# A change to a kernel

A Trainium2 kernel in raw Bass. Each change is traced through the code before it is run; then its result is given, and at the end why.

## The inputs

From the reference program:

~~~python
kernel_name = 'mk_decoder_postln_d1_seqx_r4_3c8a14'
~~~

The reference program's inputs, by name, type and shape:

~~~text
x: float32 [16, 128, 256]
ctx_1024: float32 [16, 128, 256]
L0_attn_wq: float32 [16, 256, 16]
L0_attn_bq: float32 [16, 1, 16]
L0_attn_wk: float32 [16, 256, 16]
L0_attn_bk: float32 [16, 1, 16]
L0_attn_wv: float32 [16, 256, 16]
L0_attn_bv: float32 [16, 1, 16]
L0_attn_wo: float32 [256, 256]
L0_attn_bo: float32 [256]
L0_xattn_w: float32 [256]
L0_xattn_u: float32 [256]
L0_ffn_Wg: float32 [8, 256]
L0_ffn_W1: float32 [8, 256, 1024]
L0_ffn_b1: float32 [8, 1024]
L0_ffn_W2: float32 [8, 1024, 256]
L0_ffn_b2: float32 [8, 256]
~~~

## The kernel

This version passes the check below. Parts that the changes do not touch are left out, as marked.

~~~python
import itertools
from contextlib import ExitStack
import concourse.bass as bass
from concourse import mybir
F32 = mybir.dt.float32
F32R = mybir.dt.float32r
F16 = mybir.dt.float16
BF16 = mybir.dt.bfloat16
ALU = mybir.AluOpType
ACT = mybir.ActivationFunctionType
AX_X = mybir.AxisListType.X
P = 128
EPS = 1e-5
def decoder_layer(nc, x, ctx_in, wq, wk, wv, wo, cols, bv, bo, wg, w1, b1, w2, b2, out):
    B, S, D = x.shape
    E, _, F = w1.shape
    H = 16
    DH = D // H
    C = D // P
    HC = H // C
    HQ = HC // 2
    FC = F // P
# ... lines 23 to 25 left out
    TOK = PAIR * S
    BOTH = 2 * TOK
    VW = DH + 1
# ... lines 29 to 32 left out
    assert S == P and C == 2 and DH == 16 and BOTH == 512 and NPAIR * PAIR == B
# ... lines 34 to 58 left out
    def splits(n, k):
        return [(n + d, i, q) for d, i, q in table(n).get(k, []) if n + d < VISITS and n + d not in KEPT]
    def loads(n, k):
        return [(n + d, i, q) for d, i, q in table(n).get(k, []) if n + d in KEPT]
# ... lines 63 to 86 left out
    with ExitStack() as ctx:
        def sb(name, shape, dt=F32):
            return ctx.enter_context(nc.sbuf_tensor(name, shape, dt))
        def sem(name):
            return ctx.enter_context(nc.semaphore(name))
        ident = sb("ident", [P, P])
        head_mask = sb("head_mask", [P, HC])
        parity = sb("parity", [P, 2])
        ramp = sb("ramp", [P, S])
        ones = sb("ones", [P, S])
# ... lines 97 to 103 left out
        decay = sb("decay", [P, 2, C])
        decay_row = sb("decay_row", [P, 2, C, S])
# ... lines 106 to 117 left out
        xt_hi = sb("xt_hi", [P, C, PAIR * S], F32R)
        xt_lo = sb("xt_lo", [P, C, PAIR * S], F32R)
        q_hi = sb("q_hi", [P, C, PAIR * S], F32R)
        q_lo = sb("q_lo", [P, C, PAIR * S], F32R)
        k_both = sb("k_both", [P, 2, C, PAIR * S])
        kd = sb("kd", [P, 2, C, 2, PAIR * S], F32R)
        v_all = sb("v_all", [P, PAIR, D])
        v_cat = sb("v_cat", [P, PAIR, H, 3 * VW], BF16)
        v_hi, v_mid, v_lo = (v_cat[:, :, :, i * VW:(i + 1) * VW] for i in range(3))
        pv_sum = sb("pv_sum", [P, 2, HC, VW])
        neg_max = sb("neg_max", [P, QUADS, HQ])
        probs = sb("probs", [P, 2, 2, HQ, S])
        pt_hi = sb("pt_hi", [P, 2, 2, HQ, S], F16)
        pt_lo = sb("pt_lo", [P, 2, 2, HQ, S], F16)
        inv_sum = sb("inv_sum", [P, UNITS, HC])
        att = sb("att", [P, PAIR, D])
# ... lines 134 to 139 stand in the diff
        rstd = sb("rstd", [P, 3, PAIR])
        ctx_t = sb("ctx_t", [P, C, PAIR, S])
        exp_k = sb("exp_k", [P, C, PAIR, S])
        exp_uk = sb("exp_uk", [P, C, PAIR, S])
        inc_a = sb("inc_a", [P, C, PAIR, S])
        inc_b = sb("inc_b", [P, C, PAIR, S])
        mix_all = sb("mix", [P, C, PAIR, S])
        x2_all = sb("x2", [P, 2, PAIR, D])
        x2t_hi = sb("x2t_hi", [P, C, 3, TOK], F32R)
        x2t_lo = sb("x2t_lo", [P, C, 3, TOK], F32R)
        logits = sb("logits", [P, PAIR, E])
        gate_all = sb("gate_all", [P, PAIR, 3, E], F32R)
        gate_t = sb("gate_t", [3 * E, TOK], F32R)
# ... lines 153 to 175 left out
        bank_two = [ctx.enter_context(nc.psum_tensor(f"bank{i}", [P, 2, 512], F32)) for i in range(2)]
        up_ps = [up_two[:, i] for i in range(2)]
        down_ps = [down_two[:, i] for i in range(2)]
        bank = [bank_two[i // 2][:, i % 2] for i in range(4)]
# ... lines 180 to 192 left out
        def by_chunk(t):
            return t.rearrange("p (c n) -> p c n", c=C)
# ... lines 195 to 207 left out
        decay_ready = sem("decay_ready")
        dve_setup = sem("dve_setup")
        decay_rows = sem("decay_rows")
# ... lines 211 to 221 left out
        q_ready = sem("q_ready")
        k_hi_ready = sem("k_hi_ready")
        k_rest_ready = sem("k_rest_ready")
        kd_ready = sem("kd_ready")
# ... lines 226 to 261 left out
        x2t_ps = sem("x2t_ps")
        x2t_hi_ready = sem("x2t_hi_ready")
        x2t_ready = sem("x2t_ready")
# ... lines 265 to 292 left out
        def first(p):
            return p == 0
        def direct(p):
            return p < DIRECT
        def second(p):
            return p == 1
        def head_banks(p):
            if second(p):
                return down_ps[0], down_ps[1], down_ps[0], up_ps[0]
            if first(p):
                return bank[0], bank[2], bank[1], up_ps[0]
            return bank[3], bank[2], bank[1], bank[3]
        def k_chunk(p, c):
            return (bank[2], down_ps[0])[c][:, 0:TOK] if first(p) else by_chunk(head_banks(p)[1])[:, c, :]
        def q_chunk(p, c):
# ... lines 308 to 313 stand in the diff
            return (down_ps[1], down_ps[1]) if first(b) else (bank[1], bank[3]) if second(b) else (bank[0], bank[0])
        def score_banks(p, u):
            if first(p) and u == 1:
                return up_two, down_two
            if second(p) and u < 2:
                return bank_two[1], down_two
            return bank_two
        def by_tile_head(t, half=0):
            return t[:, :, half * 2 * S:(half + 1) * 2 * S].rearrange("p b (a t) -> p b a t", a=2)
        def half(p, u):
            return u // 3 if first(p) else u % 2
        def turned(p, u):
            return (down_ps, up_ps, up_ps, bank[2:4])[u] if first(p) else bank[2:4] if u % 2 == 0 else bank[0:2]
        def value_bank(p, u):
            return (down_ps[0], down_ps[1], bank[0], bank[1])[u] if first(p) else bank[2 - 2 * (u % 2)]
# ... lines 329 to 332 left out
        def _(sp):
# ... lines 334 to 390 left out
            for n in range(VISITS):
                for k in range(len(ITEMS[n])):
# ... lines 393 to 399 left out
                    for p, s in steps(FIRST_ITEM[n] + k):
                        if s == X_BIAS and second(p):
                            load_x(p + 1)
                        if s == QK and p > 1 and p + 1 < NPAIR:
                            load_x(p + 1)
                        if s == WO and p + 1 < NPAIR:
# ... lines 406 to 412 left out
        def _(pe):
            def product(ps, hi, lo, rhs_hi, rhs_lo, first=True, last=True):
                nc.tensor.matmul(ps, hi, rhs_hi, start=first, stop=False)
                nc.tensor.matmul(ps, hi, rhs_lo, start=False, stop=False)
                return nc.tensor.matmul(ps, lo, rhs_hi, start=False, stop=last)
            def project(ps, which, c):
                for kc in range(C):
                    cols = slice(c * P, (c + 1) * P)
                    mm = product(ps, proj_hi[:, which, kc, cols], proj_lo[:, which, kc, cols],
                                 xt_hi[:, kc, :], xt_lo[:, kc, :], kc == 0, kc == C - 1)
                return mm
            def project_rows(ps, which, j, rows_hi, rows_lo):
                for kc in range(C):
                    rows = slice(j * S, (j + 1) * S)
                    mm = product(ps, rows_hi[:, kc, rows], rows_lo[:, kc, rows],
                                 proj_hi[:, which, kc, :], proj_lo[:, which, kc, :], kc == 0, kc == C - 1)
                return mm
            def turn(dst, src):
                for c in range(C):
                    for j in range(PAIR):
                        mm = nc.tensor.transpose(dst[:, c, j * S:(j + 1) * S], src[:, j, c * P:(c + 1) * P], ident[:])
                return mm
            def scores(p, u):
                c, j = divmod(u, PAIR)
                rows = slice(j * S, (j + 1) * S)
                if j == 0:
                    pe.wait_ge(kd_ready, C * p + c + 1)
                    pe.wait_ge(q_ready, chunk_done(p, c))
                if u == 2 and not first(p):
                    pe.wait_ge(att_ready, UNITS * p + 2)
                    if second(p - 1):
                        pe.wait_ge(x2_biased, p)
                if first(p) and u == 1:
                    pe.wait_ge(k_rest_ready, C)
                    pe.wait_ge(q_ready, C)
                    pe.wait_ge(v_step, 1)
                if first(p) and u == 2:
                    pe.wait_ge(probs_ready, 2)
                for last, (q, k) in enumerate(((q_hi, 0), (q_hi, 1), (q_lo, 0))):
                    for r in range(HC // 2):
                        at = slice(r * TWO, (r + 1) * TWO)
                        mm = nc.tensor.matmul(by_tile_head(score_banks(p, u)[r // 2], half(p, u))[:, r % 2], q[at, c, rows],
                                              kd[at, k, c, :, rows], start=last == 0, stop=last == 2)
                        if last == 2 and r % 2:
                            mm.then_inc(scores_ps, 1)
            def turn_probs(p, u):
                if first(p) and u == 0:
                    pe.wait_ge(probs_ready, 4)
                if first(p) and u == 2:
                    pe.wait_ge(pt_ready, 4)
                if first(p) and u == 3:
                    pe.wait_ge(probs_ready, QUADS)
                if not first(p) and u % 2 == 0:
                    if direct(p):
                        pe.wait_ge(probs_ready, QUADS * p + 2 * u + 4)
                    else:
                        pe.wait_ge(shifted, QUADS * (p - DIRECT) + 2 * u + 4)
                if second(p) and u == 1:
                    pe.wait_ge(route_step, 1)
                for i in range(2):
                    g = 2 * u + i
                    pe.wait_ge(probs_ready, QUADS * p + (g + 1))
                    for h in range(HQ):
                        mm = nc.tensor.transpose(by_head(turned(p, u)[i])[:, h, :], probs[:, u % 2, i, h, :], ident[:])
                    mm.then_inc(pt_ps, 1)
            def weigh_values(p, u):
# ... lines 479 to 481 left out
                if first(p) and u >= 2:
                    pe.wait_ge(probs_ready, QUADS)
                for i in range(2):
                    pe.wait_ge(pt_ready, QUADS * p + (2 * u + i + 1))
                    for h in range(HQ):
# ... lines 487 to 491 left out
                        mm = nc.tensor.matmul(ps[:, 0:2 * VW], lo, v_cat[:, j, head, 0:2 * VW], start=False, stop=True,
                                              skip_group_check=True)
                    mm.then_inc(pv_ps, 1)
            def attend(p, s):
                x_ps, k_bank, q_bank, v_bank = head_banks(p)
                if s == X:
                    pe.wait_ge(x_loaded, 16 * (p + 1))
                    if second(p):
# ... lines 500 to 502 left out
                    turn(by_chunk(x_ps), x_in).then_inc(xt_ps, 1)
                if s == QK:
# ... lines 505 to 509 left out
                    for i in range(2 * C):
                        which, c = ((1, 0)[i % 2], i // 2) if first(p) else ((1, 0)[i // C], i % C)
                        if first(p) and i < 2:
                            pe.wait_ge(proj_ready, i + 1)
                        project((q_chunk, k_chunk)[which](p, c), which, c).then_inc((q_ps, k_ps)[which], 1)
                if s == V:
                    if first(p):
# ... lines 517 to 519 left out
                if s == SCORES[0]:
                    if not first(p):
# ... lines 522 to 533 left out
                if s == ATT:
                    pe.wait_ge(att_ready, UNITS * (p + 1))
                    turn(by_chunk(bank[2]), att).then_inc(att_t_ps, 1)
                if s == WO:
                    if first(p):
                        pe.wait_ge(proj_ready, 4)
                    pe.wait_ge(att_t_ready, p + 1)
                    project_rows(by_tile(bank[3])[:, 0, :], 3, 0, att_hi, att_lo)
                    project_rows(by_tile(bank[3])[:, 1, :], 3, 1, att_hi, att_lo).then_inc(wo_ps, 1)
                if s == CTX:
                    pe.wait_ge(ctx_loaded, 16 * (p + 1))
                    turn(by_chunk(bank[1]), ctx_sb).then_inc(ctx_t_ps, 1)
                if s == Y1:
                    pe.wait_ge(y1_ready, p + 1)
                    turn(by_chunk(bank[0]), y1).then_inc(y1t_ps, 1)
                if s == BACK:
                    pe.wait_ge(mix_ready, p + 1)
                    for j in range(PAIR):
                        for c in range(C):
                            mm = nc.tensor.transpose(by_tile(bank[0])[:, j, c * P:(c + 1) * P], mix[:, c, j, :], ident[:])
                    mm.then_inc(x2_ps, 1)
# ... lines 555 to 565 stand in the diff
                        pe.wait_ge(dve_setup, DVE_SETUP)
                    if b < 2:
                        pe.wait_ge(k_rest_ready, C * (b + 2))
                    pe.wait_ge(x2t_ready, C * (b + 1))
                    for t in range(PAIR):
                        rows = slice(t * S, (t + 1) * S)
                        ps = logits_bank(b)[:, t * 2 * E:(t + 1) * 2 * E]
                        for kc in range(C):
                            nc.tensor.matmul(ps, x2t_hi[:, kc, b % 3, rows], wg_both[:, kc].rearrange("p k e -> p (k e)"),
                                             start=kc == 0, stop=False, skip_group_check=True)
                            mm = nc.tensor.matmul(ps[:, 0:E], x2t_lo[:, kc, b % 3, rows], wg_both[:, kc, 0, :],
                                                  start=False, stop=kc == C - 1, skip_group_check=True)
                    mm.then_inc(logits_ps, 1)
                if part == 4:
                    pe.wait_ge(gate_all_ready, b + 1)
                    for t in range(PAIR):
                        mm = nc.tensor.transpose(gate_banks(b)[0][0:3 * E, t * S:(t + 1) * S],
                                                 gate_all[:, t].rearrange("p k e -> p (k e)").bitcast(F32), ident[:])
                    mm.then_inc(gate_t_ps, 1)
                if part == 5:
                    pe.wait_ge(gate_t_ready, b + 1)
                    if first(b):
                        pe.wait_ge(dve_setup, DVE_SETUP)
                    for t in range(PAIR):
                        mm = nc.tensor.matmul(by_tile(gate_banks(b)[1])[:, t, :], gate_t[:, t * S:(t + 1) * S], b2_all[:], start=True, stop=True)
                    mm.then_inc(b2_ps, 1)
# ... lines 592 to 601 left out
            def up(n, u):
                unit = FIRST_UNIT[n] + u
                if u == 0:
                    for p in active(n):
                        if JOIN[p] == n:
                            pe.wait_ge(x2t_ready, C * (p + 1))
# ... lines 608 to 612 left out
                if units(n) == FC:
                    cols = slice(u * P, (u + 1) * P)
                    for kc in range(C):
                        mm = product(up_ps[unit % 2].rearrange("p (a t) -> p a t", a=2), w1h[:, kc, cols], w1l[:, kc, cols],
                                     tokens(x2t_hi, kc, n), tokens(x2t_lo, kc, n), kc == 0, kc == C - 1)
                else:
                    for k in range(2):
                        cols = slice((2 * u + k) * P, (2 * u + k + 1) * P)
                        for kc in range(C):
                            mm = product(up_ps[unit % 2][:, k * TOK:(k + 1) * TOK], w1h[:, kc, cols], w1l[:, kc, cols],
                                         tokens(x2t_hi, kc, n), tokens(x2t_lo, kc, n), kc == 0, kc == C - 1)
                mm.then_inc(up_done, 1)
            def down(n, u):
# ... lines 626 to 631 left out
                for k in range(2 // pairs):
                    c = u if pairs == 2 else 2 * u + k
                    for a in sorted(range(pairs), key=lambda a: freed(n, a)):
                        if c == 0 and freed(n, a):
                            pe.wait_ge(added, freed(n, a))
                        for j in range(PAIR):
                            cols = slice((k + a) * TOK + j * S, (k + a) * TOK + (j + 1) * S)
# ... lines 639 to 642 left out
                            mm = nc.tensor.matmul(ps, lo, w2h[:, c, :], start=False, stop=c == FC - 1 and j == PAIR - 1,
                                                  skip_group_check=True)
                mm.then_inc(down_done, 1)
            def idle_ones(times):
                for _ in range(times):
                    nc.tensor.matmul(bank[1][:, 0:S], ones[:], ones[:], start=True, stop=True)
# ... lines 649 to 651 left out
            pe.wait_ge(dve_setup, 1)
            idle_ones(6)
            pe.wait_ge(masks_made, MASKS)
            for p, s in FIRST_PE:
# ... lines 656 to 658 left out
                if (p, s) == (0, X):
                    idle_ones(3)
                if (p, s) == (0, V):
                    idle_products(bank[3], 3)
                if (p, s) == (0, W_3):
                    idle_products(bank[3], 6)
                if (p, s) == (0, CTX):
                    idle_products(bank[3], 4)
                if (p, s) == (1, V):
                    pe.wait_ge(ctx_t_ready, 1)
                    idle_products(bank[1], 22)
                if (p, s) == (0, BACK):
                    idle_products(bank[1], 14)
            for n in range(VISITS):
                for k, (kind, visit, u) in enumerate(ITEMS[n]):
# ... lines 674 to 677 left out
                    for part in FIRST_ROUTE.get(FIRST_ITEM[n] + k, []):
# ... lines 679 to 684 left out
        def _(act):
            def copy_k(p, c):
                act.wait_ge(k_ps, chunk_done(p, c))
                nc.scalar.activation(k_both[:, 0, c, :].bitcast(F32R), k_chunk(p, c), ACT.Identity, bias=bqk[:, 1, c:c + 1]).then_inc(k_hi_ready, 1)
            def copy_q(p, c):
                act.wait_ge(q_ps, chunk_done(p, c))
                nc.scalar.activation(q_hi[:, c, :], q_chunk(p, c), ACT.Identity, bias=bq_scaled[:, c:c + 1]).then_inc(q_hi_ready, 1)
            def attend(p, s):
                x_ps = head_banks(p)[0]
                if s == X:
                    act.wait_ge(xt_ps, p + 1)
                    nc.scalar.activation(xt_hi[:], by_chunk(x_ps), ACT.Copy).then_inc(xt_hi_ready, 1)
                for c in range(C):
                    if s == K_COPY:
# ... lines 699 to 704 stand in the diff
                            g = 2 * u + i
                            act.wait_ge(max_ready, QUADS * p + g + (1 if u % 2 or first(p) and u == 0 else 3))
                            if u >= 2:
                                act.wait_ge(pt_ps, QUADS * p + (g - 3))
                            for h in range(HQ):
                                a = nc.scalar.activation(probs[:, u % 2, i, h, :], by_tile_head(score_banks(p, u)[i], half(p, u))[:, h // 2, h % 2],
                                                         ACT.Exp, bias=neg_max[:, g, h:h + 1])
                            a.then_inc(probs_ready, 1)
                    if s == EXPS[u] and not direct(p):
                        for i in range(2):
                            act.wait_ge(shifted, QUADS * (p - DIRECT) + (2 * u + i + 1))
                            nc.scalar.activation(probs[:, u % 2, i], probs[:, u % 2, i], ACT.Exp).then_inc(probs_ready, 1)
                    if s == TURN[u]:
                        for i in range(2):
# ... lines 719 to 722 left out
                            nc.scalar.activation(pt_hi[:, u % 2, i], by_head(turned(p, u)[i]), ACT.Copy).then_inc(pt_hi_ready, 1)
                if s == ATT:
                    act.wait_ge(att_t_ps, p + 1)
                    nc.scalar.activation(att_hi[:], by_chunk(bank[2]), ACT.Copy).then_inc(att_hi_ready, 1)
                if s == CTX:
                    act.wait_ge(ctx_t_ps, p + 1)
                    nc.scalar.activation(ctx_t[:], by_cjt(bank[1]), ACT.Copy).then_inc(ctx_t_ready, 1)
                if s == XEXP:
                    act.wait_ge(y1t_ps, p + 1)
                    k = by_cjt(bank[0])
                    nc.scalar.activation(inc_b[:, :, :, 2:S], k[:, :, :, 1:S - 1], ACT.Exp, scale=-1.0).then_inc(exp_minus_ready, 1)
                    nc.scalar.activation(exp_k[:], k, ACT.Exp).then_inc(exp_k_ready, 1)
                    for c in range(C):
                        a = nc.scalar.activation(exp_uk[:, c], k[:, c], ACT.Exp, bias=wu[:, 1, c:c + 1])
                    a.then_inc(exps_ready, 1)
            def route(b, part):
# ... lines 739 to 745 stand in the diff
                if part == 4:
                    act.wait_ge(gate_t_ps, b + 1)
                    nc.scalar.activation(gate_t[:], gate_banks(b)[0][0:3 * E, 0:TOK], ACT.Copy).then_inc(gate_t_ready, 1)
            def hidden_hi(n, u):
                unit = FIRST_UNIT[n] + u
                act.wait_ge(gelu_done, unit + 1)
                if unit >= HALF:
                    act.wait_ge(down_done, unit - HALF + 1)
                nc.scalar.activation(h_hi[:, unit % HALF, :], h_all[:, unit % HALL, :], ACT.Copy).then_inc(h_hi_ready, 1)
            def hidden(n, u):
                unit, e = FIRST_UNIT[n] + u, n % E
                act.wait_ge(up_done, unit + 1)
                if unit >= HALL:
                    act.wait_ge(h_ready, unit - HALL + 1)
                for k in range(FC // units(n)):
                    col, wide = e * FC + u * FC // units(n) + k, BOTH * units(n) // FC
                    a = nc.scalar.activation(h_all[:, unit % HALL, k * wide:(k + 1) * wide],
                                             up_ps[unit % 2][:, k * wide:(k + 1) * wide],
                                             ACT.Gelu_apprx_tanh, bias=b1_all[:, col:col + 1])
                a.then_inc(gelu_done, 1)
            def split_hi(n, i, q):
                m = sequence(n, i, q)
                act.wait_ge(raw_loaded[m % RAW], 16 * (m // RAW + 1))
                if i == 1 and n > 0:
                    act.wait_ge(down_done, last_reader(n - 1, q) + 1)
                if 0 < n < E:
                    act.wait_ge(kept[i][q], 16 * 2 * n)
                nc.scalar.activation(piece((w1_hi, w2_hi)[i], i, q), raw(m, i), ACT.Copy)\
                    .then_inc((w1_hi_ready, w2_hi_ready)[i], 1)
            def split_projection(i):
                act.wait_ge(proj_loaded[i], 16)
                nc.scalar.activation(proj_hi[:, i], projections[:, i], ACT.Copy, scale=PROJ_SCALE[i]).then_inc(proj_hi_ready, 1)
            split_projection(PROJECTIONS[0])
            attend(0, X)
            for i in PROJECTIONS[1:]:
                split_projection(i)
            act.wait_ge(cols_loaded, 16 * 2)
# ... lines 783 to 797 stand in the diff
                for k, (kind, visit, u) in enumerate(ITEMS[n]):
                    for unit in up_before(FIRST_ITEM[n] + k):
                        hidden_hi(*unit)
                    if kind == "U":
                        hidden(visit, u)
                    for part in FIRST_ROUTE.get(FIRST_ITEM[n] + k, []):
                        route(0, part)
                    for p, s in steps(FIRST_ITEM[n] + k):
                        attend(p, s)
                        if s in ROUTE:
                            route(p, ROUTE.index(s))
                    for visit, i, q in splits(n, k):
                        split_hi(visit, i, q)
        @block.vector
        def _(dve):
            def low(dst, src, hi):
                return nc.vector.tensor_tensor(dst, src, hi.bitcast(F32), ALU.subtract)
# ... lines 815 to 823 left out
            def norm(src, dst, which, rstd_done, base):
                dve.wait_ge(rstd_done, base + 1)
                for j in range(len(src)):
                    i = nc.vector.tensor_scalar(dst[j], src[j], moments[:, which, j, 0:1], rstd[:, which, j:j + 1],
                                                ALU.subtract, ALU.mult)
# ... lines 829 to 831 left out
            def low_k(p, c):
                dve.wait_ge(k_hi_ready, chunk_done(p, c))
                rest(k_both[:, 1, c, :], k_chunk(p, c), bqk[:, 1, c:c + 1], k_both[:, 0, c, :]).then_inc(k_rest_ready, 1)
            def low_q(p, c):
                dve.wait_ge(q_hi_ready, chunk_done(p, c))
                rest(q_lo[:, c, :], q_chunk(p, c), bq_scaled[:, c:c + 1], q_hi[:, c, :]).then_inc(q_ready, 1)
            def diagonal(p, c):
                dve.wait_ge(k_rest_ready, C * p + c + 1)
                for a in range(2):
                    i = nc.vector.tensor_scalar(kd[:, :, c, a, :], k_both[:, :, c, :], parity[:, a:a + 1], None, ALU.mult)
                i.then_inc(kd_ready, 1)
            def scan(i, state, inc):
                for c in range(C):
                    for j in range(PAIR):
                        o = nc.vector.tensor_tensor_scan(state[:, c, j, :], decay_row[:, i, c, :], inc[:, c, j, :],
                                                         0.0, ALU.mult, ALU.add)
                return o
            def attend(p, s):
                x_ps, _, _, v_bank = head_banks(p)
                if s == X_LOW:
                    dve.wait_ge(xt_hi_ready, p + 1)
                    low(xt_lo[:], by_chunk(x_ps), xt_hi[:]).then_inc(xt_ready, 1)
                for c in range(C):
                    if s == (K_LOW if not first(p) else (K_LOW, K_LOW_1)[c]):
# ... lines 856 to 862 stand in the diff
                        dve.wait_ge(bv_loaded, 16)
                    dve.wait_ge(v_ps, p + 1)
                    for j in range(PAIR):
                        i = nc.vector.tensor_tensor(v_all[:, j], by_tile(v_bank)[:, j], bv_all[:], ALU.add)
                    i.then_inc(v_step, 1)
                for u in range(UNITS):
                    c, j = divmod(u, PAIR)
                    if s == SHIFT[u]:
                        for i in range(2):
                            g = 2 * u + i
                            dve.wait_ge(scores_ps, QUADS * p + (g + 1 if first(p) and u < 2 else 4 * (u // 2) + 4))
                            nc.vector.tensor_reduce(neg_max[:, g, :].rearrange("p (b a) -> p b a", b=2),
                                                    by_tile_head(score_banks(p, u)[i], half(p, u)), AX_X, ALU.max, negate=True).then_inc(max_ready, 1)
                        for i in range(0 if direct(p) else 2):
# ... lines 877 to 880 left out
                            nc.vector.tensor_tensor(probs[:, u % 2, i].rearrange("p (b a) t -> p b a t", b=2),
                                                    by_tile_head(score_banks(p, u)[i], half(p, u)),
                                                    neg_max[:, g, :].rearrange("p (b a o) -> p b a o", b=2, o=1).to_broadcast([P, 2, 2, S]),
# ... lines 884 to 890 left out
                    if s == VALUES[u]:
# ... lines 892 to 898 left out
                        nc.vector.tensor_tensor(att[:, j, c * P:(c + 1) * P].rearrange("p (h e) -> p h e", h=HC), rows[:, :, 0:DH],
                                                inv_sum[:, u, :].rearrange("p (h a) -> p h a", a=1).to_broadcast([P, HC, DH]),
                                                ALU.mult).then_inc(att_ready, 1)
                if s == ATT:
                    dve.wait_ge(att_hi_ready, p + 1)
                    low(att_lo[:], by_chunk(bank[2]), att_hi[:]).then_inc(att_t_ready, 1)
                if s == WO:
                    dve.wait_ge(wo_ps, p + 1)
                    dve.wait_ge(x_bo_ready, p + 1)
                    nc.vector.tensor_tensor(y1[:], by_tile(bank[3]), x_bo[:], ALU.add).then_inc(y1_sum, 1)
                    dve.wait_ge(y1_sum, p + 1)
                    moments_of([y1[:, j] for j in range(PAIR)], 0, ln1_step, p)
                if s == NORM1:
                    tiles = [y1[:, j] for j in range(PAIR)]
# ... lines 913 to 918 stand in the diff
                    dve.wait_ge(xa_step, 6 * p + 1)
                    nc.vector.tensor_tensor(mix, ctx_t[:], scan_b[:], ALU.mult).then_inc(xa_step, 1)
                    dve.wait_ge(xa_step, 6 * p + 2)
                    nc.vector.tensor_tensor(flat, flat, ramp[:].rearrange("p (a t) -> p a t", a=1).to_broadcast([P, C * PAIR, S]),
                                            ALU.add).then_inc(xa_step, 1)
                if s == RECUR[1]:
                    dve.wait_ge(exp_k_ready, p + 1)
                    nc.vector.tensor_tensor(inc_a[:, :, :, 2:S], exp_k[:, :, :, 1:S - 1], ctx_t[:, :, :, 1:S - 1],
                                            ALU.mult).then_inc(xa_step, 1)
                    dve.wait_ge(xa_step, 6 * p + 4)
                    scan(0, scan_a, inc_a).then_inc(xa_step, 1)
                if s == RECUR[2]:
                    dve.wait_ge(exps_ready, p + 1)
                    dve.wait_ge(xa_step, 6 * p + 3)
                    nc.vector.tensor_tensor(mix, mix, exp_uk[:], ALU.mult).then_inc(xa_step, 1)
                if s == RECUR[3]:
                    dve.wait_ge(xa_step, 6 * p + 6)
                    nc.vector.tensor_tensor(mix, mix, scan_a[:], ALU.add).then_inc(mix_ready, 1)
                if s == BACK:
                    dve.wait_ge(x2_ps, p + 1)
                    nc.vector.tensor_tensor(y1[:], by_tile(bank[0]), y1[:], ALU.add).then_inc(x2_sum, 1)
                    dve.wait_ge(x2_sum, p + 1)
                    moments_of([y1[:, j] for j in range(PAIR)], 1, ln2_step, p)
                if s == NORM2:
                    norm([y1[:, j] for j in range(PAIR)], [x2_all[:, p % 2, j] for j in range(PAIR)], 1, ln2_rstd, p).then_inc(x2_ready, 1)
            def over_experts(v):
                return v[:].rearrange("p (t a) -> p t a", a=1).to_broadcast([P, PAIR, E])
            def route(b, part):
# ... lines 947 to 953 stand in the diff
                    nc.vector.tensor_reduce(logits[:], halves, AX_X, ALU.add).then_inc(route_step, 1)
                    dve.wait_ge(route_step, 5 * b + 1)
                    nc.vector.tensor_reduce(route_max[:], logits[:], AX_X, ALU.max, negate=True).then_inc(route_step, 1)
                    dve.wait_ge(route_step, 5 * b + 2)
                    nc.vector.tensor_tensor(logits[:], logits[:], over_experts(route_max), ALU.add).then_inc(route_step, 1)
                if part == 3:
                    dve.wait_ge(route_exp, b + 1)
                    nc.vector.tensor_reduce(route_sum[:], route_exps[:], AX_X, ALU.add).then_inc(route_step, 1)
                    dve.wait_ge(route_step, 5 * b + 4)
                    nc.vector.reciprocal(route_inv[:], route_sum[:]).then_inc(route_step, 1)
                    dve.wait_ge(route_step, 5 * b + 5)
                    nc.vector.tensor_tensor(gate[:, b % 3], route_exps[:], over_experts(route_inv), ALU.mult).then_inc(gate_ready, 1)
# ... lines 966 to 971 left out
                    low(gate_all[:, :, 1], gate[:, b % 3], gate_all[:, :, 0]).then_inc(gate_all_ready, 1)
                if part == 5:
                    dve.wait_ge(b2_ps, b + 1)
                    nc.vector.tensor_tensor(x2_all[:, b % 2], by_tile(gate_banks(b)[1]), x2_all[:, b % 2], ALU.add).then_inc(x2_biased, 1)
            def hidden_lo(n, u):
                unit = FIRST_UNIT[n] + u
                dve.wait_ge(h_hi_ready, unit + 1)
                low(h_lo[:, unit % HALF, :], h_all[:, unit % HALL, :], h_hi[:, unit % HALF, :]).then_inc(h_ready, 1)
            def add_expert(n):
                dve.wait_ge(down_done, FIRST_UNIT[n + 1])
                for a, p in enumerate(ring(n)):
# ... lines 983 to 986 left out
                    for t in range(PAIR):
                        nc.vector.scalar_tensor_tensor(out=acc[:, p % 2, t, :], in0=by_tile(down_ps[down_banks(n)[a]])[:, t, :],
                                                       scalar=gate[:, p % 3, t, n % E:n % E + 1],
                                                       in1=x2_all[:, p % 2, t, :] if n == JOIN[p] else acc[:, p % 2, t, :],
                                                       op0=ALU.mult, op1=ALU.add).then_inc(added, 1)
            def split_lo(n, i, q):
                m = sequence(n, i, q)
                dve.wait_ge((w1_hi_ready, w2_hi_ready)[i], G * turn_of(n) + q + 1)
                low(piece((w1_lo, w2_lo)[i], i, q), raw(m, i), piece((w1_hi, w2_hi)[i], i, q))\
# ... lines 996 to 1003 left out
            def split_projection(i):
                dve.wait_ge(proj_hi_ready, PROJECTIONS.index(i) + 1)
                nc.vector.scalar_tensor_tensor(out=proj_lo[:, i], in0=projections[:, i], scalar=PROJ_SCALE[i],
                                               in1=proj_hi[:, i].bitcast(F32), op0=ALU.mult, op1=ALU.subtract).then_inc(proj_ready, 1)
            nc.vector.memset(ones[:], 1.0).then_inc(dve_setup, 1)
# ... lines 1009 to 1013 left out
            dve.wait_ge(dve_setup, 1)
            nc.vector.tensor_tensor_scan(ramp[:], ones[:], ones[:], 0.0, ALU.mult, ALU.add).then_inc(dve_setup, 1)
            dve.wait_ge(dve_setup, 2)
            nc.vector.tensor_scalar(ramp[:], ramp[:], -2.0, 0.0, ALU.add, ALU.max)
            dve.wait_ge(masks_made, MASKS)
            nc.vector.tensor_reduce(parity[:], head_mask[:].rearrange("p (g a) -> p a g", a=2), AX_X, ALU.add).then_inc(parity_ready, 1)
            dve.wait_ge(parity_ready, 1)
            split_projection(PROJECTIONS[0])
            attend(0, X_LOW)
            for i in PROJECTIONS[1:]:
                split_projection(i)
            for p, s in FIRST_DVE:
                attend(p, s)
                if first(p) and s == SETUP_AT:
                    dve.wait_ge(act_setup, 3)
                    dve.wait_ge(masks_made, MASKS + 2)
                    low(wg_both[:, :, 1, :], wg_raw[:], wg_both[:, :, 0, :])
                    nc.vector.tensor_scalar(b2_raw[:], b2_raw[:], third[:, 0:1], None, ALU.mult)
                    nc.vector.tensor_scalar(third[:, 1:2], third[:, 0:1], -2.0, 1.0, ALU.mult, ALU.add).then_inc(dve_setup, 1)
# ... lines 1033 to 1045 stand in the diff
                for k in range(len(ITEMS[n])):
                    for done, left in ended(FIRST_ITEM[n] + k - 1):
                        add_expert(done)
                        for p in left:
                            finish(p, 0)
                    for unit in up_before(FIRST_ITEM[n] + k):
                        hidden_lo(*unit)
                    for part in FIRST_ROUTE.get(FIRST_ITEM[n] + k, []):
                        route(0, part)
                    for p, s in steps(FIRST_ITEM[n] + k):
                        attend(p, s)
                        if s in ROUTE:
# ... lines 1058 to 1067 left out
        def _(pool):
# ... lines 1069 to 1075 left out
            def attend(p, s):
                if s == X_BIAS:
                    pool.wait_ge(x_loaded, 16 * (p + 1))
                    if not first(p):
# ... lines 1080 to 1083 left out
                if s == WO:
                    root(0, PAIR, ln1_step, ln1_eps, ln1_rstd, p)
                if s == V_SPLIT:
                    if second(p):
                        pool.wait_ge(x2t_ready, C)
# ... lines 1089 to 1096 left out
                if s == BACK:
# ... lines 1098 to 1105 left out
            nc.gpsimd.memset(ident[:], 0.0).then_inc(masks_made, 1)
# ... lines 1107 to 1110 left out
            nc.gpsimd.affine_select(out=ident[:], in_=ident[:], compare_op=ALU.not_equal, fill=1.0,
# ... lines 1112 to 1122 left out
            for p, s in FIRST_POOL:
                attend(p, s)
                for i, q in FIRST_SPLIT_LOW.get((p, s), []):
# ... lines 1126 to 1134 left out
(X, X_LOW, X_BIAS, QK, K_COPY, Q_COPY, K_LOW, Q_LOW, DIAG_0, DIAG_1, V, V_ADD, V_SPLIT,
 S_0, S_1, S_2, S_3, M_0, M_1, M_2, M_3, E_0, E_1, E_2, E_3, T_0, T_1, T_2, T_3, W_0, W_1, W_2, W_3,
 ATT, CTX, WO, NORM1, Y1, XEXP, REC_0, REC_1, REC_2, REC_3, BACK, NORM2,
 R_TURN, R_LOGITS, R_MAX, R_GATE, R_GATE_T, R_BIAS, K_LOW_1, Q_LOW_1) = range(53)
DIAGONAL = (DIAG_0, DIAG_1)
SCORES, SHIFT = (S_0, S_1, S_2, S_3), (M_0, M_1, M_2, M_3)
EXPS, TURN, VALUES = (E_0, E_1, E_2, E_3), (T_0, T_1, T_2, T_3), (W_0, W_1, W_2, W_3)
RECUR = (REC_0, REC_1, REC_2, REC_3)
ROUTE = (R_TURN, R_LOGITS, R_MAX, R_GATE, R_GATE_T, R_BIAS)
JOIN = (0, 5, 9, 13, 17, 21, 25, 29)
STEADY = {X: -66, X_LOW: -65, X_BIAS: -65, QK: -63, K_COPY: -63, Q_COPY: -63, K_LOW: -62, DIAG_0: -62, Q_LOW: -61, V: -60,
          V_ADD: -59, V_SPLIT: -58, S_0: -57, M_0: -57, S_1: -57, M_1: -57, DIAG_1: -53, E_0: -52, E_1: -52, T_0: -49, T_1: -48, W_0: -45, W_1: -43,
          S_2: -41, M_2: -41, S_3: -41, M_3: -41, E_2: -36, E_3: -36, T_2: -33, T_3: -32, W_2: -29, W_3: -27,
# ... lines 1148 to 1158 stand in the diff
HALL, HALF, RAW = 3, 4, 12
NORM3_AFTER, STORE_AFTER = 3, 5
FIRST_PIECES = [(0, 0, 0), (0, 0, 1), (0, 0, 2), (0, 0, 3), (0, 1, 0), (0, 1, 1), (0, 1, 2)]
FREE_FIRST = {0: [(0, 1, 3)], 1: [(1, 0, 0)], 2: [(1, 0, 1)], 3: [(1, 0, 2)]}
FREE = [[{0: [(0, 0, 3)], 1: [(1, 0, 0)], 2: [(0, 1, 0)], 3: [(0, 1, 1)], 4: [(1, 0, 1)], 5: [(0, 1, 2)], 6: [(1, 0, 2)],
          7: [(0, 1, 3)]},
         {0: [(0, 0, 3)], 2: [(0, 1, 0)], 3: [(0, 1, 1)], 4: [(1, 0, 0)], 5: [(0, 1, 2)], 7: [(0, 1, 3)], 8: [(1, 0, 1)],
          11: [(1, 1, 0)], 12: [(1, 0, 2)], 15: [(1, 1, 1)], 16: [(1, 0, 3)]}],
        [{1: [(1, 0, 0)], 2: [(0, 1, 2)], 3: [(1, 0, 1)], 5: [(1, 0, 2)], 6: [(0, 1, 3)]},
# ... lines 1168 to 1185 stand in the diff
DVE_SETUP = 4
def kernel(**inputs):
    import numpy as _np
    import concourse.bacc as _bacc
    from concourse.bass_utils import run_bass_kernel_spmd as _run
    a = {k.replace("L0_", ""): _np.asarray(v) for k, v in inputs.items()}
    D = a["x"].shape[2]
    E, F = a["ffn_b1"].shape
    by_in = lambda w: w.transpose(1, 0, 2).reshape(D, D)
    laid = {
        "x": a["x"], "ctx": a["ctx_1024"],
        "wq": by_in(a["attn_wq"]), "wk": by_in(a["attn_wk"]), "wv": by_in(a["attn_wv"]), "wo": a["attn_wo"].T,
# ... lines 1198 to 1212 left out
~~~

## The check

Each version is built for the chip and then run in the instruction-level simulator with its race detector on. The run must end, and the outputs must be finite and agree with the reference within bounds. A version can fail by a data race, a semaphore race, a deadlock, NaN or inf, wrong values, a read of memory that it has not written, or a refusal by the build. The simulator fills memory that was never written with NaN and refuses most reads of bytes that still belong to an earlier tile. The race detector takes semaphore waits and drains, with what follows from them, as order. Queue order serves between TensorE's matmuls and transposes, except in the row-tile case below; on another engine it does not order a compute instruction's write after an earlier compute instruction's read, whatever the distance. It also counts as data races, when nothing orders them, two engines on one PSUM bank and 32-partition quadrant, reads included; two matmuls from different row tiles of one tiling mode into one bank and quadrant; and two Pool instructions in which different Q7 cores both read or both write the same 16 partitions, the cores being counted from each operand's start partition. A wait on an engine's compute instruction covers its earlier compute instructions. Most reads of SBUF or PSUM bytes last written under another tensor's name are refused, padding included.

## Change 1, to the kernel above

~~~diff
--- before.py
+++ after.py
@@ -134,6 +134,7 @@
         att_hi = sb("att_hi", [P, C, PAIR * S], F32R)
         att_lo = sb("att_lo", [P, C, PAIR * S], F32R)
         y1 = sb("y1", [P, PAIR, D])
+        spare = sb("spare", [P, 1])
         stats = sb("stats", [P, PAIR, 6])
         moments = sb("moments", [P, 3, PAIR, 2])
         var_eps = sb("var_eps", [P, 3, PAIR])
@@ -308,6 +309,8 @@
             return (bank[1], down_ps[1])[c][:, 0:TOK] if first(p) else by_chunk(head_banks(p)[2])[:, c, :]
         def chunk_done(p, c):
             return C * p + (c + 1 if first(p) else C)
+        def back_bank(b, c):
+            return by_chunk(bank[0])[:, c, :] if second(b) else bank[c][:, 0:TOK]
         def logits_bank(b):
             return bank[0] if first(b) else bank[2]
         def gate_banks(b):
@@ -555,11 +558,9 @@
             def route(b, part):
                 if part == 0:
                     pe.wait_ge(x2_ready, b + 1)
-                    if second(b):
-                        pe.wait_ge(q_ready, C * (b + 2))
                     for c in range(C):
                         for t in range(PAIR):
-                            mm = nc.tensor.transpose(bank[c][:, t * S:(t + 1) * S], x2_all[:, b % 2, t, c * P:(c + 1) * P], ident[:])
+                            mm = nc.tensor.transpose(back_bank(b, c)[:, t * S:(t + 1) * S], x2_all[:, b % 2, t, c * P:(c + 1) * P], ident[:])
                         mm.then_inc(x2t_ps, 1)
                 if part == 1:
                     if first(b):
@@ -699,6 +700,11 @@
                         copy_k(p, c)
                     if s == Q_COPY or s == K_COPY and first(p):
                         copy_q(p, c)
+                    if s == DIAGONAL[c] and second(p):
+                        act.wait_ge(k_rest_ready, C * (p + 1))
+                        for a in range(2):
+                            i = nc.scalar.activation(kd[:, :, c, a, :], k_both[:, :, c, :], ACT.Copy, scale=parity[:, a:a + 1])
+                        i.then_inc(kd_ready, 1)
                 for u in range(UNITS):
                     if s == EXPS[u] and direct(p):
                         for i in range(2):
@@ -739,7 +745,7 @@
                 if part == 0:
                     for c in range(C):
                         act.wait_ge(x2t_ps, C * b + (c + 1))
-                        nc.scalar.activation(x2t_hi[:, c, b % 3, :], bank[c][:, 0:TOK], ACT.Copy).then_inc(x2t_hi_ready, 1)
+                        nc.scalar.activation(x2t_hi[:, c, b % 3, :], back_bank(b, c), ACT.Copy).then_inc(x2t_hi_ready, 1)
                 if part == 3:
                     act.wait_ge(route_step, 5 * b + 3)
                     nc.scalar.activation(route_exps[:], logits[:], ACT.Exp).then_inc(route_exp, 1)
@@ -783,15 +789,26 @@
             nc.scalar.activation(bq_scaled[:], bqk[:, 0, :], ACT.Copy, scale=DH ** -0.5).then_inc(act_setup, 1)
             act.wait_ge(act_setup, 1)
             for p, s in FIRST_ACT:
+                if s == R_TURN:
+                    nc.scalar.activation(spare[:], ones[:, 0:1], ACT.Gelu_apprx_tanh)
                 attend(p, s)
                 if first(p) and s == V:
                     nc.scalar.activation(decay[:, 0, :], wu[:, 0, :], ACT.Exp, scale=-1.0)
                     nc.scalar.activation(decay[:, 1, :], wu[:, 0, :], ACT.Exp).then_inc(decay_ready, 1)
+                    act.wait_ge(decay_ready, 1)
+                    act.wait_ge(dve_setup, 1)
+                    for i in range(2):
+                        for c in range(C):
+                            a = nc.scalar.activation(decay_row[:, i, c, :], ones[:], ACT.Copy, scale=decay[:, i, c:c + 1])
+                    a.then_inc(decay_rows, 1)
+                    for i, q in FIRST_SPLIT[(0, V)]:
+                        split_hi(0, i, q)
                     act.wait_ge(consts_loaded, 16 * CONSTS)
                     nc.scalar.activation(b2_hi[:], b2_raw[:], ACT.Copy).then_inc(act_setup, 1)
                     nc.scalar.activation(wg_both[:, :, 0, :], wg_raw[:], ACT.Copy).then_inc(act_setup, 1)
-                for i, q in FIRST_SPLIT.get((p, s), []):
-                    split_hi(0, i, q)
+                if s != V:
+                    for i, q in FIRST_SPLIT.get((p, s), []):
+                        split_hi(0, i, q)
                 if s in ROUTE:
                     route(p, ROUTE.index(s))
             for n in range(VISITS):
@@ -856,7 +873,7 @@
                         low_k(p, c)
                     if s == (Q_LOW if not first(p) else (Q_LOW, Q_LOW_1)[c]):
                         low_q(p, c)
-                    if s == DIAGONAL[c]:
+                    if s == DIAGONAL[c] and not second(p):
                         diagonal(p, c)
                 if s == V_ADD:
                     if first(p):
@@ -913,6 +930,8 @@
                     norm(tiles, tiles, 0, ln1_rstd, p).then_inc(y1_ready, 1)
                 if s == RECUR[0]:
                     flat = mix.rearrange("p c j t -> p (c j) t")
+                    if first(p):
+                        dve.wait_ge(decay_rows, 1)
                     dve.wait_ge(exp_minus_ready, p + 1)
                     dve.wait_ge(ctx_t_ready, p + 1)
                     scan(1, scan_b, inc_b).then_inc(xa_step, 1)
@@ -947,7 +966,7 @@
                 if part == 0:
                     for c in range(C):
                         dve.wait_ge(x2t_hi_ready, C * b + (c + 1))
-                        low(x2t_lo[:, c, b % 3, :], bank[c][:, 0:TOK], x2t_hi[:, c, b % 3, :]).then_inc(x2t_ready, 1)
+                        low(x2t_lo[:, c, b % 3, :], back_bank(b, c), x2t_hi[:, c, b % 3, :]).then_inc(x2t_ready, 1)
                 if part == 2:
                     dve.wait_ge(logits_ps, b + 1)
                     halves = logits_bank(b)[:, 0:PAIR * 2 * E].rearrange("p (t k e) -> p t e k", t=PAIR, k=2)
@@ -1033,13 +1052,6 @@
                     dve.wait_ge(dve_setup, DVE_SETUP - 1)
                     nc.vector.scalar_tensor_tensor(out=b2_all[:], in0=b2_hi[:].bitcast(F32), scalar=third[:, 1:2], in1=b2_raw[:],
                                                    op0=ALU.mult, op1=ALU.add).then_inc(dve_setup, 1)
-                if first(p) and s == DECAY_AT:
-                    dve.wait_ge(decay_ready, 1)
-                    for i in range(2):
-                        for c in range(C):
-                            a = nc.vector.tensor_scalar(decay_row[:, i, c, :], ones[:], decay[:, i, c:c + 1], None, ALU.mult)
-                    a.then_inc(decay_rows, 1)
-                    dve.wait_ge(decay_rows, 1)
                 if s in ROUTE:
                     route(p, ROUTE.index(s))
             for n in range(VISITS):
@@ -1148,11 +1160,11 @@
           ATT: -24, CTX: -23, WO: -21, NORM1: -19, Y1: -18, XEXP: -18, REC_0: -18, REC_1: -16, REC_2: -14, REC_3: -13,
           BACK: -9, NORM2: -7, R_TURN: -5, R_LOGITS: -3, R_MAX: -2, R_GATE: 0, R_GATE_T: 3, R_BIAS: 5}
 EARLY = [
-    {E_0: 0, E_1: 1, T_0: 2, T_1: 3, W_0: 5, W_1: 6, X_BIAS: 6, S_2: 8, M_2: 8, S_3: 8, M_3: 8, E_2: 10, E_3: 11, T_2: 14, T_3: 15, W_2: 17, W_3: 18, ATT: 20, CTX: 20,
-     WO: 22, NORM1: 24, Y1: 26, XEXP: 26, REC_0: 26, REC_1: 27, REC_2: 28, REC_3: 28, BACK: 31, NORM2: 31, R_TURN: 33,
-     R_LOGITS: 35, R_MAX: 36, R_GATE: 41, R_GATE_T: 50, R_BIAS: 51},
-    {X: 24, X_LOW: 25, X_BIAS: 27, QK: 28, K_COPY: 28, Q_COPY: 28, K_LOW: 30, Q_LOW: 31, DIAG_0: 33, V: 32, V_ADD: 34, V_SPLIT: 35,
-     S_0: 37, M_0: 37, S_1: 37, M_1: 37, DIAG_1: 40, E_0: 41, E_1: 42, T_0: 44, T_1: 45, W_0: 48, W_1: 49, S_2: 53, M_2: 53, S_3: 53, M_3: 53, E_2: 57, E_3: 58,
+    {E_0: 3, E_1: 3, X_BIAS: 6, T_0: 7, T_1: 8, W_0: 10, W_1: 11, S_2: 13, M_2: 13, S_3: 13, M_3: 13, E_2: 15, E_3: 15, T_2: 17, T_3: 18, W_2: 20, W_3: 21,
+     ATT: 22, CTX: 22, WO: 23, NORM1: 25, Y1: 26, XEXP: 26, REC_0: 27, REC_1: 28, REC_2: 29, REC_3: 29, BACK: 31, NORM2: 32, R_TURN: 34,
+     R_LOGITS: 36, R_MAX: 37, R_GATE: 41, R_GATE_T: 50, R_BIAS: 51},
+    {X: 25, X_LOW: 26, X_BIAS: 27, QK: 29, K_COPY: 29, Q_COPY: 29, K_LOW: 30, Q_LOW: 32, DIAG_0: 33, V: 32, V_ADD: 35, V_SPLIT: 36,
+     S_0: 38, M_0: 38, S_1: 38, M_1: 38, DIAG_1: 40, E_0: 41, E_1: 41, T_0: 44, T_1: 45, W_0: 48, W_1: 49, S_2: 53, M_2: 53, S_3: 53, M_3: 53, E_2: 57, E_3: 57,
      T_2: 60, T_3: 61, W_2: 64, W_3: 65, ATT: 68, CTX: 69, WO: 71, NORM1: 73, Y1: 76, XEXP: 76, REC_0: 76, REC_1: 77, REC_2: 79,
      REC_3: 80, BACK: 84, NORM2: 85, R_TURN: 87, R_LOGITS: 89, R_MAX: 90, R_GATE: 91, R_GATE_T: 95, R_BIAS: 97}]
 LAG = 3
@@ -1168,18 +1180,18 @@
          {2: [(0, 1, 2)], 3: [(1, 0, 0)], 6: [(0, 1, 3)], 7: [(1, 0, 1)], 10: [(1, 1, 0)], 11: [(1, 0, 2)], 14: [(1, 1, 1)],
           15: [(1, 0, 3)]}]]
 FIRST_PE = ([(0, s) for s in (X, QK, V, S_0, S_1, S_2, S_3, T_0, T_1, W_0, T_2, W_1, T_3, W_2)]
-            + [(1, X), (0, W_3), (0, ATT), (0, CTX), (0, WO), (1, QK), (0, Y1), (1, V), (0, BACK), (0, R_TURN), (1, S_0), (1, S_1)])
-FIRST_ACT = ([(0, s) for s in (K_COPY, V, E_0, E_1, E_2, T_0, T_1, E_3, T_2, T_3)]
-             + [(1, X), (0, ATT), (0, CTX), (1, K_COPY), (0, XEXP), (1, Q_COPY), (0, R_TURN)])
-FIRST_DVE = ([(0, s) for s in (K_LOW, DIAG_0, Q_LOW, K_LOW_1, Q_LOW_1, DIAG_1, M_0, V_ADD, M_1, M_2, M_3, T_0, T_1, W_0, W_1, T_2, T_3, W_2)]
+            + [(1, X), (0, W_3), (0, ATT), (0, CTX), (0, WO), (1, QK), (0, Y1), (1, V), (0, BACK), (1, S_0), (1, S_1), (0, R_TURN)])
+FIRST_ACT = ([(0, s) for s in (K_COPY, V, E_0, E_1, T_0, E_2, T_1, E_3, T_2, T_3)]
+             + [(1, X), (0, ATT), (0, CTX), (1, K_COPY), (0, XEXP), (1, Q_COPY), (1, DIAG_0), (1, DIAG_1), (0, R_TURN)])
+FIRST_DVE = ([(0, s) for s in (K_LOW, DIAG_0, Q_LOW, K_LOW_1, Q_LOW_1, DIAG_1, V_ADD, M_0, M_1, M_2, M_3, T_0, T_1, W_0, W_1, T_2, T_3, W_2)]
              + [(0, W_3), (1, X_LOW), (0, ATT), (0, WO), (0, NORM1), (1, K_LOW), (0, REC_0), (0, REC_1), (0, REC_2), (0, REC_3), (1, V_ADD),
-                (0, BACK), (1, DIAG_0), (0, NORM2), (1, Q_LOW), (0, R_TURN), (1, DIAG_1), (1, M_0), (1, M_1)])
+                (0, BACK), (1, Q_LOW), (0, NORM2), (0, R_TURN), (1, M_0), (1, M_1)])
 FIRST_POOL = [(0, V_SPLIT), (0, X_BIAS), (0, WO), (0, BACK), (1, V_SPLIT)]
-FIRST_ROUTE = {0: [1], 1: [2, 3], 6: [4], 8: [5]}
-FIRST_SPLIT = {(0, V): [(0, 0), (0, 1), (0, 2)], (0, E_1): [(0, 3), (1, 0), (1, 1), (1, 2)]}
+FIRST_ROUTE = {0: [1], 1: [2], 3: [3], 8: [4], 10: [5]}
+FIRST_SPLIT = {(0, V): [(0, 0), (0, 1), (0, 2)], (0, T_3): [(0, 3), (1, 0), (1, 1), (1, 2)]}
 FIRST_SPLIT_LOW = {(0, X_BIAS): [(0, 0), (0, 1), (0, 2), (0, 3), (1, 0), (1, 1), (1, 2)]}
-SETUP_AT, DECAY_AT = ATT, M_3
-DIRECT = 3
+SETUP_AT = ATT
+DIRECT = 1
 PROJECTIONS = (1, 0, 2, 3)
 PROJ_SCALE = (0.25, 1.0, 1.0, 1.0)
 MASKS = 6
~~~

### Trace

1. Hunks in order.
   - `spare` [P, 1] is added.
   - `back_bank(b, c)` is added: for b == 1 both chunks lie in `bank[0]`, otherwise `bank[c]`.
   - PE route part 0 loses `pe.wait_ge(q_ready, C * (b + 2))` and writes `back_bank`.
   - ACT attend gains a diagonal for pair 1: it writes `kd`, reads `k_both` and `parity`, waits `k_rest_ready`, increments `kd_ready`.
   - ACT route part 0 reads `back_bank`.
   - ACT setup: a Gelu into `spare`; `decay_row` is made on ACT; the split of (0, V) moves earlier.
   - DVE skips the diagonal of pair 1, waits `decay_rows` in RECUR[0], reads `back_bank` in route part 0, and loses the decay block.
   - Tables: EARLY, the FIRST_* lists, FIRST_ROUTE, FIRST_SPLIT; DECAY_AT goes; DIRECT falls from 3 to 1.

2. `spare` is written by one ACT instruction at R_TURN, which stands once in FIRST_ACT. Its input `ones` is written under `dve_setup` 1, and ACT waits `act.wait_ge(dve_setup, 1)` earlier, at (0, V). Nothing printed reads `spare`. One float per partition is no space concern.

3. `back_bank` for b = 0: c = 0 gives `bank[0][:, 0:256]`, c = 1 gives `bank[1][:, 0:256]`. These are two banks, as before. PE writes bank 1 while ACT reads bank 0; no shared bank.

4. `back_bank` for b = 1: `by_chunk` is `"p (c n) -> p c n"` with C = 2, so `bank[0]`, 512 fp32 or 2 KiB, splits into columns 0:256 and 256:512. `bank[i]` is `bank_two[i // 2][:, i % 2]`, so this is exactly one PSUM bank. Chunk 0 and chunk 1 now share bank 0 on all four quadrants. Is chunk 1 held back until chunk 0 has been read?
   - PE loop: `for c in range(C): for t in range(PAIR):` transposes, then `mm.then_inc(x2t_ps, 1)`. At b = 1 the value goes 2 to 3 after c = 0 and to 4 after c = 1. PE has only `pe.wait_ge(x2_ready, b + 1)` in front of the loop, and nothing between the chunks.
   - ACT: `act.wait_ge(x2t_ps, C * b + (c + 1))`, that is 3 for c = 0. It then reads `back_bank(1, 0)`, bank 0 columns 0:256.
   - So the ACT read needs only the first two transposes, and the PE transposes of c = 1 into bank 0 columns 256:512 need only `x2_ready` 2. No semaphore goes from that ACT read back to PE before c = 1.

5. Could PE finish both chunks before ACT starts, by some other edge? ACT's first wait is 3, not 4. Compare `chunk_done`, which returns `C * p + C` for pairs whose two chunks share a bank; `copy_k`, `copy_q`, `low_k` and `low_q` use it. Route part 0 has no such form; its ACT wait is an unchanged context line. The PE write and the ACT read of bank 0 are unordered. The Trainium skill's PSUM page says that two engines on one bank and quadrant at once collide even on disjoint columns, and the hardware does not arbitrate.

6. DVE against ACT at b = 1: DVE waits `x2t_hi_ready` at `C * b + (c + 1)` = 3, met by ACT's chunk 0, and reads `back_bank(1, 0)`. ACT's chunk 1 read waits only `x2t_ps` 4. Both read bank 0, unordered: a second conflict of the same kind, reads included. DVE chunk 0 may also meet PE's chunk 1 write.

7. Is that code reached with b = 1? EARLY[0] has `R_TURN: 34`, and the item loop runs `route(p, ROUTE.index(s))` for steps in ROUTE, so part 0 with b = 1 runs on ACT, and on PE and DVE by the same step table. The remaining question is whether an earlier fault comes first.

8. Removed `q_ready` wait: it protected `bank[1]`, which holds pair 2's q (`head_banks(2)` third entry). The b = 1 turn no longer writes bank 1. Bank 0 was last used by BACK of pair 1, read by DVE into `y1`; `x2_ready` 2 follows from that. The removal itself is consistent.

9. ACT diagonal of pair 1: `act.wait_ge(k_rest_ready, 4)` covers both chunks, and DVE issues (1, K_LOW) before (0, REC_0), so it can be met. `kd` was read by pair 0's scores; DVE's M_2 waits `scores_ps` 8, its `max_ready` reaches ACT in E_2, so the overwrite is ordered. `kd_ready` goes 2 to 4, as PE's `C * p + c + 1` expects. The operands are SBUF, with a [P, 1] scale, which ACT takes. `parity` was written before any DVE `k_rest_ready` increment.

10. `decay_row` on ACT: `decay_ready` 1 sits on the second Exp and covers the first. The first DVE reader is RECUR[0] of pair 0, behind `dve.wait_ge(decay_rows, 1)`. The lost DVE waits are replaced there.

11. Startup order for pair 0. ACT: E_0, E_1, T_0, E_2, T_1, E_3. T_0 on PE needs `probs_ready` 4 from E_0 and E_1. E_2 needs `pt_ps` 1 and 2, from T_0. E_3 needs `pt_ps` 3 and 4, from T_1. PE's T_2 needs `pt_ready` 4 and `probs_ready` up to 6; T_3 needs 8. DVE's V_ADD before M_0 needs `v_ps` 1, and PE issues V before S_0. No cycle appears.

12. DIRECT = 1: pair 1 now passes through `shifted`, with counts `QUADS * (p - DIRECT)` starting at 0. PE's u = 0 wait is 4, and u = 2 needs 8; DVE's M_0 to M_3 supply them. The DVE waits before writing `probs` are left out, so that part cannot be judged.

13. Ranking. The startup shows no cycle, illegal operand or unwritten read in the printed lines. The fault of step 5 holds on every schedule, since no edge orders PE's chunk 1 transposes against ACT's chunk 0 read in bank 0; step 6 adds ACT against DVE. The forecast is a data race on PSUM bank 0 in the route of pair 1.

Verdict before the run: it fails with a data race (chance of passing: 4 in 100).

### Result

The version failed with a data race.

~~~text
PsumBankConflict: PSUM bank conflict (core 0): Activation READ(bank0) and the earlier PE WRITE(bank0) both use PSUM bank 4, partitions 0-31, and nothing orders them: the earlier instruction is PE instruction #962 and engine Activation is only synchronized with PE instructions through #960.
Prior Instruction I-2419 :  PE Matmult out=[dt.float32@bank0_set+384:[[1024, 128], [1, 128]]] in=[dt.float32@ident_set:[[128, 128], [1, 128]], dt.float32@x2_set+896:[[1024, 128], [1, 128]]] start_tensor_calc=True stop_tensor_calc=True is_transpose=True tile_size=(128, 128) tile_position=(0, 0)  update:S[x2t_ps]++1
Current Instruction I-9898 : ACT Activation wait:S[x2t_ps]>=3 out=[dt.float32r@x2t_hi_set+256:[[1536, 128], [1, 256]]] in=[dt.float32@bank0_set:[[1024, 128], [1, 256]], 0, 1, 0] func=ActivationFunctionType.Copy  update:S[x2t_hi_ready]++1
~~~

## Trying a fix

Steps 4 to 6 found it. Bank 4 is bank0: the ACT read waits for x2t_ps>=3, synchronized through PE #960, while PE #962 is the last chunk 1 transpose, at +384. ACT must await both transposed chunks and DVE both ACT reads, at b = 1.

~~~diff
--- before.py
+++ after.py
@@ -745,5 +745,5 @@
                 if part == 0:
                     for c in range(C):
-                        act.wait_ge(x2t_ps, C * b + (c + 1))
+                        act.wait_ge(x2t_ps, C * b + (C if second(b) else c + 1))
                         nc.scalar.activation(x2t_hi[:, c, b % 3, :], back_bank(b, c), ACT.Copy).then_inc(x2t_hi_ready, 1)
                 if part == 3:
@@ -966,5 +966,5 @@
                 if part == 0:
                     for c in range(C):
-                        dve.wait_ge(x2t_hi_ready, C * b + (c + 1))
+                        dve.wait_ge(x2t_hi_ready, C * b + (C if second(b) else c + 1))
                         low(x2t_lo[:, c, b % 3, :], back_bank(b, c), x2t_hi[:, c, b % 3, :]).then_inc(x2t_ready, 1)
                 if part == 2:
~~~

At b = 1 both waits become 4. PE issues both chunks without waiting on ACT, and ACT issues both copies without waiting on DVE, so neither stricter wait closes a cycle. PE, ACT and DVE then use bank0 in turn. Other pairs keep their counts. The remaining risk is a later user of bank0 or bank1 that the removed q_ready wait had ordered, or DIRECT = 1 through left-out lines; the printed waits make that less likely. Chance of passing: 84 in 100.

The patched version passed the check.

The run confirms the two waits together; it tested neither alone, and the patched version was not run on a chip. The patch cures the fault rather than quieting the check: with both chunks in one bank, an order between these accesses is needed. At b = 1 it gives up the overlap of PE's second chunk with ACT's first read, and of ACT's second read with DVE's first. `back_bank` is another place to mend, but a turn of pair 1 that writes `bank[1]` again would need the removed `q_ready` wait to be judged again.

## Why change 1 failed

The rule, that two engines on one PSUM bank and quadrant conflict even on disjoint columns, reads included, is in the document's check and on the Trainium skill's PSUM page. Before the change, `bank[c]` put chunk 1 in another bank, so a wait for chunk 0 alone was enough.

A run on a chip could go wrong too: the PSUM page reports `PSUM_COLLISION` and wrong read data for TensorE writes against ScalarE reads that overlap.

The trace in hindsight. The forecast was right. Steps 4 and 5 decided it, with `chunk_done` as the contrasting form. Step 6's second conflict, DVE's chunk 0 read against ACT's chunk 1 read, was not run to; the patched version closes it with DVE's wait for 4. Step 8's "Bank 0 was last used by BACK of pair 1" is not shown, as `steps` and `FIRST_ITEM` are left out. Step 12's supply of `shifted` and step 7's PE and DVE calls also rest partly on unprinted lines. The passing run settles these doubts for the check only.

To carry over. When a change moves two separately signalled chunks from two PSUM banks into one, recount each reader's wait: it must cover every access to the same quadrant of that bank by another engine that nothing else orders, reads included, not just the writes to its own columns.
